# A change to a kernel

A Trainium2 kernel in raw Bass. Each change is traced through the code before it is run; then its result is given, and at the end why.

## The inputs

From the reference program:

~~~python
kernel_name = 'mk_recurrent_d1_jaxref_r4_dbd21a'
_drawn_inputs = setup_inputs
def setup_inputs(seed: int=0):
    np.random.seed(seed)
    _w = jnp.asarray
    def _L0_attn_setup():
        import jax, jax.numpy as jnp
        import numpy as np
        K_FACTOR = 0.5
        key = jax.random.key(seed)
        k1, k2, k3, k4 = jax.random.split(key, 4)
        B, S, H, I = (1, 512, 1024, 2752)
        x = jax.random.normal(k1, (B, S, H), dtype=jnp.float32)
        w_gate = jax.random.normal(k2, (I, H), dtype=jnp.float32) * 0.02
        w_up = jax.random.normal(k3, (I, H), dtype=jnp.float32) * 0.02
        w_down = jax.random.normal(k4, (H, I), dtype=jnp.float32) * 0.02
        return {'x': x, 'w_gate': w_gate, 'w_up': w_up, 'w_down': w_down}
    _L0_attn_in = _L0_attn_setup()
    def _L0_ffn_setup():
        import jax, jax.numpy as jnp
        import numpy as np
        D = 1024
        F = 2752
        B, S = (4, 512)
        key = jax.random.key(seed)
        k_x, k_g, k_u, k_d = jax.random.split(key, 4)
        scale = 0.02
        return {'x': jax.random.normal(k_x, (B, S, D), dtype=jnp.float32), 'W_gate': jax.random.normal(k_g, (F, D), dtype=jnp.float32) * scale, 'W_up': jax.random.normal(k_u, (F, D), dtype=jnp.float32) * scale, 'W_down': jax.random.normal(k_d, (D, F), dtype=jnp.float32) * scale}
    _L0_ffn_in = _L0_ffn_setup()
    _d = {'L0_attn_x': _L0_attn_in['x'], 'L0_attn_w_gate': _L0_attn_in['w_gate'], 'L0_attn_w_up': _L0_attn_in['w_up'], 'L0_attn_w_down': _L0_attn_in['w_down'], 'L0_ffn_W_gate': _L0_ffn_in['W_gate'], 'L0_ffn_W_up': _L0_ffn_in['W_up'], 'L0_ffn_W_down': _L0_ffn_in['W_down']}
    _x0 = _d['L0_attn_x']
    _d['L0_attn_x'] = jax.random.normal(jax.random.fold_in(jax.random.key(seed), 1), (4, 512, 1024), dtype=_x0.dtype)
    del _x0
    return _d
def setup_inputs(seed=0):
    import zlib
    import numpy as np
    out = dict(_drawn_inputs(seed))
    spreads = {}
    factors = {}
    for name, (base, spread) in spreads.items():
        noise = np.random.default_rng([zlib.crc32(name.encode()), seed]).standard_normal(out[name].shape)
        drawn = base * np.exp(spread * noise) if base else spread * noise
        out[name] = jnp.asarray(drawn.astype(out[name].dtype))
    for name, factor in factors.items():
        out[name] = (out[name] * factor).astype(out[name].dtype)
    return out
~~~

## The kernel

This version passes the check below. Parts that the changes do not touch are left out, as marked.

~~~python
from contextlib import ExitStack
import concourse.bass as bass
from concourse import mybir
F32 = mybir.dt.float32
F32R = mybir.dt.float32r
U32 = mybir.dt.uint32
I16 = mybir.dt.int16
BF16 = mybir.dt.bfloat16
ALU = mybir.AluOpType
ACT = mybir.ActivationFunctionType
P = 128
TOKENS = 2048
H = 1024
I = 2752
K_ZERO = int(0.5 * I)
EPS = 1e-5
TB = 512
NB = TOKENS // TB
NT = TB // P
KC = H // P
SLAB = 512
NS = I // SLAB
REST = I - NS * SLAB
SLABS = NS + 1
NJ = -(-I // P)
TAIL = I - (NJ - 1) * P
RING = 4
AHEAD = RING - 1
# ... lines 29 to 32 left out
REST0 = NS * KC
# ... lines 34 to 36 left out
ROUNDS = 31
# ... lines 38 to 41 left out
ROUNDS_FIRST = 2
TWO_AFTER = (1, 4, 6, 9, 11, 14, 16, 19)
ROUNDS_AFTER = []
for chunk in range(PAIRS * GROUPS):
    first = ROUNDS_AFTER[-1].stop if chunk else ROUNDS_FIRST
    ROUNDS_AFTER.append(range(first, first + (2 if chunk in TWO_AFTER else 1)))
ROUNDS_B = ROUNDS_AFTER[-1].stop
LOWS_ROUND = 5
LOWS_CHECK = 7
LOWS_MASKS = ((8, 9, 10, 10, 11, 11), (12, 14, 14, 14, 15, 15), (17, 18, 18, 19, 19, 20), (21, 22, 22, 22, 22, 22))
TURN_FIRST = 10
SQUARE = 32
SQUARES_STEP = 10
# ... lines 55 to 62 stand in the diff
X_SQUARES_AT = 9
X_SQUARES_STEP = 11
X_PARTS_AT = 15
LAST = 3
assert OUT_POOL == NT - 1
assert TILES % RING == 0 and B0 % RING == 0 and BD0 % RING == 0 and AD0 % RING == 2
assert 2 * TAIL == P and NJ == PAIRS * GROUPS + 2 and NJ == 4 * LOOP4 + 6
assert ROUNDS_B + 1 == ROUNDS and LOWS_MASKS[-1][-1] == NJ
assert AD0 % RING == RING - 2
assert TURN_FIRST - AHEAD >= -(-16 * NT // SQUARES_STEP)
assert 4 * REST * 4 <= 4 * H and I % 2 == 0 and TOKENS % TB == 0
STAGES = 4
# ... lines 75 to 85 left out
def stage_at(m):
    s = (m - 3) // 2
    return s if m % 2 == 1 and 0 <= s < NJ else None
# ... lines 89 to 92 left out
def build(nc, x, w_a, w_rest, w_b, w_tail, wd_b, wd_a, out):
# ... lines 94 to 97 left out
    with ExitStack() as ctx:
# ... lines 99 to 109 left out
        xnT = at("xnT", [KC, 2, TB], F32R, xn_at)
# ... lines 111 to 115 left out
        prods = at("prods", [NT, I], F32, take(NT * I * 4))
        x_feat = prods[:, :, H:2 * H].rearrange("p t (k n) -> p t k n", k=KC // NT)
        hid_at = take(NJ * TB * 4)
        hid_buf = at("hid_buf", [NJ * TB], F32, hid_at)
        hid_b = hid_buf[:, :].rearrange("p (j n) -> p j n", j=NJ)
        silu_g = hid_buf[:, 0:NT * H].rearrange("p (t h) -> p t h", t=NT)
        x_res = hid_buf[:, NT * H:2 * NT * H].rearrange("p (t h) -> p t h", t=NT)
        ring_at = take(RING * 2 * H * 4)
        w_split = [at(f"w_split{q}", [2, H], F32R, ring_at + q * 8 * H) for q in range(RING)]
        w_hi = [w_split[q][:, 0, :] for q in range(RING)]
        w_lo = [w_split[q][:, 1, :] for q in range(RING)]
        w_raw = [at(f"w_raw{q}", [H], F32, ring_at + q * 8 * H + 4 * H) for q in range(RING)]
        w_stage = [at(f"w_stage{q}", [2, H], F32R, hid_at + q * 8 * H) for q in range(STAGES)]
        w_stage_raw = [at(f"w_stage_raw{q}", [H], F32, hid_at + q * 8 * H + 4 * H) for q in range(STAGES)]
        ranks = at("ranks", [I], I16, take(2 * I))
        signs_row = at("signs_row", [I], BF16, take(2 * I))
        signs_up = at("signs_up", [2, I], BF16, xn_at + KC // 2 * 2 * TB * 4)
        signs = [signs_row[:, :], signs_up[:, 0, :], signs_up[:, 1, :], signs_row[:, :]]
        ident = at("ident", [P], F32, take(4 * P))
        def small(name, shape, dt=F32):
            n = 4
            for s in shape:
                n *= s
            return at(name, shape, dt, take(n))
        stats = small("stats", [NT, 2, 6])
        mean_var = small("mean_var", [NT, 2])
        var = small("var", [NT])
# ... lines 143 to 148 stand in the diff
        accept = small("accept", [NT], U32)
        ones = small("ones", [NT], U32)
        counts = small("counts", [NT])
        limits = small("limits", [NT])
        sign_sum = small("sign_sum", [NT])
        need2 = small("need2", [1])
# ... lines 155 to 160 stand in the diff
        hi_ready = sem("hi_ready")
        lo_ready = sem("lo_ready")
        stage_landed = [sem(f"stage_landed{q}") for q in range(STAGES)]
        stage_hi = sem("stage_hi")
        stage_lo = sem("stage_lo")
# ... lines 166 to 168 left out
        ln_step = sem("ln_step")
        xn_normed = sem("xn_normed")
        xn_shift = sem("xn_shift")
        xn_scaled = sem("xn_scaled")
        xn_turned = sem("xn_turned")
        xn_squares = sem("xn_squares")
        xn_hi = sem("xn_hi")
        xn_ready = sem("xn_ready")
# ... lines 177 to 207 left out
        def _(sp):
            sp.sem_inc(tiles_done, RING)
# ... lines 210 to 220 left out
            def load(b, m):
                q, w = m % RING, width(m)
                sp.wait_ge(tiles_done, b * TILES + m + 1)
# ... lines 224 to 227 left out
                if is_split(b, m):
                    sp.dma_start(w_raw[q][:, 0:w], raw_source(m)).then_inc(landed[q], 16)
# ... lines 230 to 234 left out
            def spill(m):
                q, w = m % RING, width(m)
                sp.wait_ge(lo_ready, splits_before(0, m) + 1)
# ... lines 238 to 245 left out
            def load_x(b, t):
                sp.dma_start(prods[:, t, 0:H], x_v[b][:, t, :]).then_inc(x_landed[t], 16)
            def between(b, m):
                if b > 0 and m == RING:
                    store(b - 1)
                if AD0 + 4 <= m < AD0 + 4 + NT and b < NB - 1:
                    load_x(b + 1, m - AD0 - 4)
                if AD0 + 4 + NT <= m < AD0 + 4 + 2 * NT:
                    t = m - AD0 - 4 - NT
                    sp.dma_start(x_res[:, t, :], x_v[b][:, t, :]).then_inc(xres_landed[t], 16)
            def store(b):
                for t in range(NT):
                    if t < OUT_POOL:
                        sp.wait_ge(out_ready, b * OUT_POOL + (t + 1))
# ... lines 260 to 270 stand in the diff
                        spill(TILES - 2 + m)
                    if b == 0 and stage_at(m - 1) is not None:
                        spill_stage(stage_at(m - 1))
                    if b == 0 and stage_at(m + 2) is not None:
                        load_stage(stage_at(m + 2))
# ... lines 276 to 282 left out
            for half in range(2):
                cols = slice(half * TB, (half + 1) * TB)
                sp.wait_ge(out_last, (NB - 1) * (NT - OUT_POOL) + (half + 2))
                sp.dma_start(out_v[NB - 1][:, NT - 1, cols], x_res[:, NT - 1, cols]).then_inc(stored, 16)
            sp.wait_ge(stored, 16 * (NT * NB + 1) + 16)
        @block.tensor
        def _(pe):
            def run(b, last_block):
                def weights(m, i=0):
                    if is_split(b, m):
                        pe.wait_ge(lo_ready, i * RING + (splits_before(b, m) + 1))
                    else:
                        pe.wait_ge(landed[m % RING], (b * TURNS + i + m // RING) * 16 + 16)
                def down_tile(t, q, s, first=False, last=False, halves=range(2)):
                    hi = hid_ring[:, s, 0, t * P:(t + 1) * P]
                    lo = hid_ring[:, s, 1, t * P:(t + 1) * P]
                    passes = ((hi, w_hi[q]),) if last else ((hi, w_hi[q]), (hi, w_lo[q]), (lo, w_hi[q]))
                    for n, (h, w) in enumerate(passes):
                        for half in halves:
                            ins = pe.matmul(ps[:, 2 * t + half, :], h, w[:, half * TB:(half + 1) * TB],
                                            start=(first and n == 0), stop=last)
                    return ins
                def down_rows(q, s):
                    for t in range(NT):
                        for half in range(2):
                            part = slice(half * TAIL, (half + 1) * TAIL)
                            pe.matmul(ps[:, 2 * t + half, :], hid_ring[part, s, half, t * P:(t + 1) * P],
                                      w_lo[q][part, half * TB:(half + 1) * TB], start=False, stop=False)
                def down(m, hid_n, q, s, i=0, first=False, order=range(NT), bank_free=None):
                    weights(m, i)
                    pe.wait_ge(hid_lo, hid_n + 1)
                    for t in order:
                        for semaphore, value in bank_free(t) if bank_free else ():
                            pe.wait_ge(semaphore, value)
                        ins = down_tile(t, q, s, first)
                    ins.then_inc(tiles_done, 1)
                def down_last(at, hid_n, mm, turn):
# ... lines 320 to 323 left out
                    for t in range(NT - 1):
                        for j in range(NJ - LAST, NJ):
                            ins = down_tile(t, (at + j) % RING, (j + turn) % RING, last=(j == NJ - 1))
                        ins.then_inc(mm, 1)
                    for half in range(2):
                        for j in range(NJ - LAST, NJ):
                            ins = down_tile(NT - 1, (at + j) % RING, (j + turn) % RING, last=(j == NJ - 1), halves=(half,))
                            if half == 1:
                                ins.then_inc(tiles_done, 1)
                        if half == 0:
                            ins.then_inc(mm, 1)
                def down_rest(at, hid_at, mm, turn):
                    for j in range(1, RING):
                        down(at + j, b * (2 * NJ) + hid_at + j, (at + j) % RING, (j + turn) % RING)
                    with pe.Fori(1, LOOP4) as i:
                        for r in range(RING):
                            down(at + r, b * (2 * NJ) + i * RING + (hid_at + r), (at + r) % RING, (r + turn) % RING, i)
                    by_tile = last_block and at == AD0
                    for j in range(LOOP4 * RING, NJ - (LAST if by_tile else 2)):
                        down(at + j, b * (2 * NJ) + hid_at + j, (at + j) % RING, (j + turn) % RING)
                    if by_tile:
                        down_last(at, b * (2 * NJ) + hid_at, mm, turn)
                    else:
                        down(at + (NJ - 2), b * (2 * NJ) + hid_at + (NJ - 2), at % RING, turn)
                        weights(at + (NJ - 1))
                        pe.wait_ge(hid_lo, b * (2 * NJ) + hid_at + NJ)
                        down_rows((at + 1) % RING, (turn + 1) % RING)
                        for t in range(NT):
                            ins = down_tile(t, (at + 1) % RING, (turn + 1) % RING, last=True)
                            ins.then_inc(mm if t < NT - 1 else tiles_done, 1)
# ... lines 354 to 375 stand in the diff
                            pe.wait_ge(ad_free, b * NT + (t + 1))
                        hi = xnT[:, k, 0, t * P:(t + 1) * P]
# ... lines 378 to 392 stand in the diff
                                   b * (SLABS * NT) + s * NT).then_inc(tiles_done, 1)
                for k in range(KC):
                    if k % 2 == 0:
                        weights(REST0 + k // 2)
                    at_col = k % 2 * 2 * REST
                    ins = a_products(k, k // 2 % RING, slice(at_col, at_col + 2 * REST), None, b * (SLABS * NT) + NS * NT)
                    if k % 2 == 1:
                        ins.then_inc(tiles_done, 1)
                def b_tile(q, bank, chunks, first, last):
                    for n, k in enumerate(chunks):
                        hi = w_hi[q][:, n * P:(n + 1) * P]
                        lo = w_lo[q][:, n * P:(n + 1) * P]
                        pe.matmul(ps[:, bank, :], hi, xnT[:, k, 0, :], start=(first and n == 0), stop=False)
                        pe.matmul(ps[:, bank, :], hi, xnT[:, k, 1, :], start=False, stop=False)
                        ins = pe.matmul(ps[:, bank, :], lo, xnT[:, k, 0, :], start=False, stop=(last and k == KC - 1))
                    ins.then_inc(tiles_done, 1)
                def b_chunk(i, c, tail=False):
                    pe.wait_ge(b_free, b * NJ + i * PAIRS + (c + 1))
                    pe.wait_ge(a_free, b * (SLABS * NT) + (SLABS * NT + c + 1))
                    for u in range(2):
                        m = B0 + 2 * c + u
                        weights(m, i * 2)
                        if tail:
                            b_tile(m % RING, 2 * c, range(u * KC // 2, (u + 1) * KC // 2), u == 0, u == 1)
# ... lines 417 to 436 left out
        def _(act):
            def hi(b, m):
                if m < TILES and is_split(b, m):
                    q, w = m % RING, width(m)
                    act.wait_ge(landed[q], (b * TURNS + m // RING) * 16 + 16)
                    act.activation(w_hi[q][:, 0:w], w_raw[q][:, 0:w], ACT.Copy).then_inc(hi_ready, 1)
            def hi_stage(s):
                act.wait_ge(stage_landed[s % STAGES], 16 * (s // STAGES) + 16)
                act.activation(w_stage[s % STAGES][:, 0, :], w_stage_raw[s % STAGES][:, :], ACT.Copy).then_inc(stage_hi, 1)
            def xn_high(n):
                k = K_ORDER[n]
                act.activation(xnT[:, k, 0, :], x_feat[:, k // 2, k % 2, :], ACT.Copy).then_inc(xn_hi, 1)
            def run(b, first_block):
                def hid_split(dst, src, rows=P):
                    if rows == TAIL:
                        act.activation(hid_ring[TAIL:P, dst, 1, :], src[0:TAIL], ACT.Copy)
                    act.activation(hid_ring[0:rows, dst, 0, :], src[0:rows], ACT.Copy).then_inc(hid_hi, 1)
                def count(n):
                    act.wait_ge(cand_ready, b * (ROUNDS + 1) + n + 1)
                    for t in range(DVE_ROWS, NT):
                        if t > DVE_ROWS:
                            act.wait_ge(act_counted, b * (ROUNDS * ACT_ROWS) + n * ACT_ROWS + (t - DVE_ROWS))
# ... lines 459 to 474 stand in the diff
                    last_tile = b * TILES + (s * KC + (KC - 1) if s < NS else B0 - 1)
                    if t < NT - 1:
                        act.wait_ge(a_mm, b * (SLABS * (NT - 1)) + s * (NT - 1) + (t + 1))
                    else:
                        act.wait_ge(tiles_done, last_tile + 1 + RING)
                    act.activation(keys[:, t, s * SLAB:s * SLAB + wide], ps[:, 2 * t, 0:wide], ACT.Silu).then_inc(a_silu, 1)
                for m in range(AHEAD, B0 + AHEAD):
                    done = m - AHEAD
                    if done < REST0 and done % KC == KC - 1:
                        for t in range(NT):
                            silu_a(done // KC, t, SLAB)
                    elif done == B0 - 1:
                        for t in range(NT):
# ... lines 488 to 494 stand in the diff
                    if first_block and c % PAIRS == 0 and c // PAIRS < STAGES:
                        slot = c // PAIRS
                        act.wait_ge(stage_spilled[slot], 16 * len(range(slot, NJ, STAGES)))
                    act.activation(hid_b[0:rows, c, :], ps[0:rows, 2 * (c % PAIRS), :], ACT.Silu).then_inc(b_silu, 1)
                for n in range(ROUNDS_FIRST):
                    count(n)
                    if n == 0:
                        hi(b, B0 + 3)
                for c, rounds in enumerate(ROUNDS_AFTER):
                    silu_b(c)
                    hi(b, B0 + 2 * c + 4)
                    if c == 0:
                        hi(b, B0 + 5)
                    for n in rounds:
                        count(n)
                        if n == rounds.start and c > 0:
                            hi(b, B0 + 2 * c + 5)
                silu_b(NJ - 2)
                for j in range(AHEAD):
                    if j == 0:
                        act.wait_ge(tiles_done, b * TILES + (BD0 - 1 + RING))
                        act.wait_ge(b_free, b * NJ + (PAIRS + AHEAD))
# ... lines 517 to 527 left out
                for j in range(NJ):
                    if j + AHEAD < NJ:
                        if j > 0:
                            act.wait_ge(tiles_done, b * TILES + (BD0 + j + RING))
# ... lines 532 to 541 left out
                def silu_g_of(t):
                    if t < NT - 1:
                        act.wait_ge(bd_mm, b * (NT - 1) + (t + 1))
                    else:
                        act.wait_ge(tiles_done, b * TILES + (AD0 + RING))
                    act.activation(silu_g[:, t, :], ps[:, 2 * t:2 * t + 2, :], ACT.Silu).then_inc(g_ready, 1)
# ... lines 548 to 550 left out
                act.wait_ge(tiles_done, b * TILES + (AD0 - 2 + RING))
# ... lines 552 to 557 left out
                for j in range(NJ):
                    if j + AHEAD == TURN_FIRST:
                        hi(b, AD0 + j + AHEAD)
                    if j + AHEAD < NJ:
                        act.wait_ge(tiles_done, b * TILES + (AD0 + j + RING))
# ... lines 563 to 570 left out
                if b < NB - 1:
                    for n, j in ((4, NJ - 4), (5, NJ - 3)):
                        act.wait_ge(tiles_done, b * TILES + (AD0 + j + 1 + RING))
# ... lines 574 to 576 left out
                    act.wait_ge(tiles_done, b * TILES + (TILES + RING))
# ... lines 578 to 584 left out
        def _(pool):
            pool.memset(ident[:, :], 0.0).then_inc(ident_ready, 1)
            pool.wait_ge(ident_ready, 1)
            pool.affine_select(out=ident[:, :], in_=ident[:, :], compare_op=ALU.not_equal, fill=1.0, base=0,
                               pattern=[[-1, P]], channel_multiplier=1).then_inc(ident_ready, 1)
            def low(b, m):
# ... lines 591 to 594 left out
                elif AD0 + AHEAD <= m < TILES:
                    pool.wait_ge(hid_lo, NJ + (m - AD0) + 1)
                pool.wait_ge(hi_ready, splits_before(b, m) + 1)
                pool.tensor_tensor(w_lo[q][:, 0:w], w_raw[q][:, 0:w], w_hi[q][:, 0:w].bitcast(F32),
                                   ALU.subtract).then_inc(lo_ready, 1)
            def low_stage(s):
                stage = w_stage[s % STAGES]
                pool.wait_ge(stage_hi, s + 1)
                pool.tensor_tensor(stage[:, 1, :], w_stage_raw[s % STAGES][:, :], stage[:, 0, :].bitcast(F32),
                                   ALU.subtract).then_inc(stage_lo, 1)
# ... lines 605 to 618 stand in the diff
                for t in range(OUT_POOL if b < NB - 1 else OUT_POOL - 1):
                    pool.wait_ge(xres_landed[t], b * 16 + 16)
                    pool.wait_ge(ad_free, b * NT + (NT + t + 1))
                    pool.tensor_tensor(x_res[:, t, :], x_res[:, t, :], silu_g[:, t, :], ALU.add).then_inc(out_ready, 1)
        @block.vector
        def _(dve):
            dve.memset(need2[:, :], 0.0).then_inc(consts, 1)
            dve.memset(ones[:, :], 1)
            dve.memset(limits[:, 0:DVE_ROWS], K_ZERO - 0.5)
            dve.memset(limits[:, DVE_ROWS:NT], 2 * K_ZERO - I - 0.5).then_inc(consts, 1)
            dve.sem_inc(a_free, NT)
            dve.sem_inc(b_free, PAIRS)
            dve.sem_inc(ad_free, NT)
# ... lines 632 to 681 stand in the diff
                at_token = t * P + rows
                return dve.transpose(x_feat[cols:cols + SQUARE, :, :, at_token:at_token + SQUARE], src)
            def last_outputs(b, t):
                dve.wait_ge(xres_landed[t], b * 16 + 16)
                dve.wait_ge(ad_free, b * NT + (NT + t + 1))
                dve.tensor_tensor(x_res[:, t, :], x_res[:, t, :], silu_g[:, t, :], ALU.add).then_inc(out_last, 1)
            def run(b, last_block):
                def search_round(n):
                    dve.wait_ge(cand_ready, b * (ROUNDS + 1) + n + 1)
                    done = b * (ROUNDS * ROUND_STEPS) + n * ROUND_STEPS
                    for t in range(DVE_ROWS):
                        if t > 0:
                            dve.wait_ge(sel_step, done + t)
                        dve.tensor_scalar(ranks[:, :], keys[:, t, :], cand_f[:, t:t + 1], 0.0, ALU.is_lt, ALU.add,
                                          accum_out=counts[:, t:t + 1]).then_inc(sel_step, 1)
                    dve.wait_ge(sel_step, done + DVE_ROWS)
                    dve.wait_ge(act_counted, b * (ROUNDS * ACT_ROWS) + n * ACT_ROWS + ACT_ROWS)
                    dve.tensor_tensor(accept[:, :], counts[:, :], limits[:, :], ALU.is_le).then_inc(sel_step, 1)
                    dve.wait_ge(sel_step, done + (DVE_ROWS + 1))
                    dve.tensor_scalar(bit[:, :], bit[:, :], 1, None, ALU.logical_shift_right).then_inc(sel_step, 1)
                    dve.copy_predicated(found[:, :], accept[:, :], cand[:, :]).then_inc(sel_step, 1)
                    dve.wait_ge(sel_step, done + ROUND_STEPS)
                    dve.tensor_tensor(cand[:, :], found[:, :], bit[:, :], ALU.bitwise_or).then_inc(cand_ready, 1)
                def hid_lo_part(s, src, n, last=False):
                    dve.wait_ge(hid_hi, n + 1)
                    if last:
                        dve.tensor_tensor(hid_ring[TAIL:P, s, 0, :], src[0:TAIL], hid_ring[0:TAIL, s, 0, :].bitcast(F32),
# ... lines 709 to 718 stand in the diff
                def prod_keys(s, wide):
                    cols = slice(s * SLAB, s * SLAB + wide)
                    bank, up = (1, 0) if s < NS else (0, REST)
                    for t in range(NT):
                        dve.wait_ge(a_silu, b * (SLABS * NT) + s * NT + (t + 1))
                        dve.tensor_tensor(prods[:, t, cols], ps[:, 2 * t + bank, up:up + wide], keys[:, t, cols], ALU.mult).then_inc(a_free, 1)
                    dve.wait_ge(a_free, b * (SLABS * NT) + s * NT + 2 * NT)
                    for t in range(NT):
                        dve.tensor_scalar(key_bits[:, t, cols], key_bits[:, t, cols], 0x7FFFFFFF, None, ALU.bitwise_and).then_inc(a_key, 1)
                for s in range(SLABS):
                    prod_keys(s, SLAB if s < NS else REST)
# ... lines 730 to 735 left out
                def product_b(c):
                    pair = c % PAIRS
                    dve.wait_ge(b_silu, b * NJ + (c + 1))
                    dve.wait_ge(tiles_done, b * TILES + (B0 + 2 * c + 2 + RING))
                    chunk = hid_b[:, c, :]
                    if c == NJ - 1:
                        dve.tensor_tensor(chunk[0:TAIL], ps[TAIL:P, 2 * pair, :], chunk[0:TAIL], ALU.mult).then_inc(b_free, 1)
                    else:
                        dve.tensor_tensor(chunk, ps[:, 2 * pair + 1, :], chunk, ALU.mult).then_inc(b_free, 1)
# ... lines 745 to 757 left out
                def check_found():
                    dve.tensor_tensor(cand[:, :], found[:, :], ones[:, :], ALU.add).then_inc(chk_step, 1)
# ... lines 760 to 768 left out
                def mask_ties(t):
# ... lines 770 to 775 left out
                    dve.tensor_tensor_scan(ranks[:, :], ranks[:, :], ranks[:, :], 0.0, ALU.add, ALU.add).then_inc(tie_step, 1)
                def mask_prods(t):
                    base = b * (5 * NT) + 5 * t
                    dve.wait_ge(tie_step, base + 2)
                    dve.scalar_tensor_tensor(out=need2[:, :], in0=ranks[:, I - 1:I], scalar=0.5, in1=sign_sum[:, t:t + 1],
                                             op0=ALU.mult, op1=ALU.subtract).then_inc(tie_step, 1)
# ... lines 782 to 789 left out
                    dve.tensor_tensor(prods[:, t, 0:I], prods[:, t, 0:I], ranks[:, :], ALU.mult).then_inc(masked, 1)
# ... lines 791 to 796 left out
                def turn_first(t, rows, cols):
                    src = prods[rows:rows + SQUARE, t, 0:TURN_FIRST * P].rearrange("p (c f) -> p c f", f=P)[:, :, cols:cols + SQUARE]
                    return dve.transpose(hid_a[cols:cols + SQUARE, 0:TURN_FIRST, t * P + rows:t * P + rows + SQUARE], src)
                def turn_others(t, rows, cols):
                    chunks, at, end = (NJ - TURN_FIRST, TAIL, I) if cols < TAIL else (NJ - 1 - TURN_FIRST, 0, (NJ - 1) * P)
                    src = prods[rows:rows + SQUARE, t, TURN_FIRST * P - at:end].rearrange("p (c f) -> p c f", f=P)
                    src = src[:, :, at + cols:at + cols + SQUARE]
# ... lines 804 to 812 left out
                for t in range(NT):
# ... lines 814 to 820 left out
                    for quarter in range(4):
                        for rows, cols in squares[4 * quarter:4 * quarter + 4]:
                            ins = turn_first(t, rows, cols)
                        if quarter < 3:
                            lows_to(LOWS_MASKS[t][2 + quarter])
                    if t == NT - 1:
                        ins.then_inc(ha_first, 1)
                    lows_to(LOWS_MASKS[t][5])
                for c in range(AHEAD):
                    hid_lo_part((AD0 + c) % RING, hid_a[:, c, :], b * (2 * NJ) + (NJ + c))
                all_squares = [(t, rows, cols) for t in range(NT) for rows, cols in squares]
                for j in range(NJ - AHEAD):
                    hid_lo_part((AD0 + j + AHEAD) % RING, hid_a[:, j + AHEAD, :], b * (2 * NJ) + (NJ + j + AHEAD), j + AHEAD == NJ - 1)
                    for square in all_squares[j * SQUARES_STEP:(j + 1) * SQUARES_STEP]:
                        ins = turn_others(*square)
                        if square == all_squares[-1]:
                            ins.then_inc(ha_squares, 1)
# ... lines 838 to 849 stand in the diff
                                ins.then_inc(xn_squares, 1)
                        if j > X_PARTS_AT:
                            xn_low(b + 1, j - X_PARTS_AT - 1)
                if not last_block:
                    for n in range(NJ - 1 - AHEAD - X_PARTS_AT, 6):
                        xn_low(b + 1, n)
                for t in range(NT - 1 if last_block else NT):
                    if t < NT - 1:
                        dve.wait_ge(ad_mm, b * (NT - 1) + (t + 1))
                    else:
                        dve.wait_ge(tiles_done, b * TILES + (TILES + RING))
                    dve.wait_ge(g_ready, b * NT + (t + 1))
# ... lines 862 to 874 stand in the diff
            dve.wait_ge(g_ready, NB * NT)
            dve.wait_ge(xres_landed[t], NB * 16)
            for half in range(2):
                cols = slice(half * TB, (half + 1) * TB)
                if half == 0:
                    dve.wait_ge(ad_mm, NB * (NT - 1) + 1)
                else:
                    dve.wait_ge(tiles_done, NB * TILES + RING)
                dve.tensor_tensor(silu_g[:, t, cols], ps[:, 2 * t + half, :], silu_g[:, t, cols], ALU.mult).then_inc(ad_free, 1)
                dve.wait_ge(ad_free, NB * NT + (NT + half))
                dve.tensor_tensor(x_res[:, t, cols], x_res[:, t, cols], silu_g[:, t, cols], ALU.add).then_inc(out_last, 1)
def kernel(L0_attn_x, L0_attn_w_gate, L0_attn_w_up, L0_attn_w_down, L0_ffn_W_gate, L0_ffn_W_up, L0_ffn_W_down):
# ... lines 887 to 889 left out
    x = np.ascontiguousarray(np.asarray(L0_attn_x).reshape(TOKENS, H))
    gate_up = [np.asarray(w) for w in (L0_attn_w_gate, L0_attn_w_up)]
    whole = [w[:NS * SLAB].reshape(NS, SLAB, KC, P).transpose(0, 2, 3, 1) for w in gate_up]
    w_a = np.ascontiguousarray(np.concatenate(whole, axis=3)).reshape(REST0, P, 2 * SLAB)
    rest = [w[NS * SLAB:].reshape(REST, KC // 2, 2, P).transpose(1, 3, 2, 0) for w in gate_up]
    w_rest = np.ascontiguousarray(np.stack(rest, axis=3)).reshape(KC // 2, P, 4 * REST)
    gate_up = [np.asarray(w) for w in (L0_ffn_W_gate, L0_ffn_W_up)]
    whole = [w[:(NJ - 1) * P].reshape(NJ - 1, P, KC, P).transpose(0, 3, 2, 1) for w in gate_up]
    w_b = np.ascontiguousarray(np.stack(whole, axis=1)).reshape(B_TILES - 2, P, H)
# ... lines 899 to 911 left out
~~~

## The check

Each version is built for the chip and then run in the instruction-level simulator with its race detector on. The run must end, and the outputs must be finite and agree with the reference within bounds. A version can fail by a data race, a semaphore race, a deadlock, NaN or inf, wrong values, a read of memory that it has not written, or a refusal by the build. The simulator fills memory that was never written with NaN and refuses most reads of bytes that still belong to an earlier tile. The race detector takes semaphore waits and drains, with what follows from them, as order. Queue order serves between TensorE's matmuls and transposes, except in the row-tile case below; on another engine it does not order a compute instruction's write after an earlier compute instruction's read, whatever the distance. It also counts as data races, when nothing orders them, two engines on one PSUM bank and 32-partition quadrant, reads included; two matmuls from different row tiles of one tiling mode into one bank and quadrant; and two Pool instructions in which different Q7 cores both read or both write the same 16 partitions, the cores being counted from each operand's start partition. A wait on an engine's compute instruction covers its earlier compute instructions. Most reads of SBUF or PSUM bytes last written under another tensor's name are refused, padding included.

## Change 1, to the kernel above

~~~diff
--- before.py
+++ after.py
@@ -55,8 +55,10 @@
 SIGNS_AT = (1, 1, 3, 6)
 LOOP4 = NJ // 4 - 1
 OUT_POOL = 3
-ACT_NORM = 2
-WARM = 84
+WARM = 64
+STAGE = NT // 2
+FIRST_TILES = RING
+X_BANK = 2 * STAGE
 K_ORDER = (4, 5, 6, 7, 0, 1, 2, 3)
 STATS_AT = 6
 NORM_AT = 8
@@ -143,6 +145,7 @@
         rstd = small("rstd", [NT])
         newton = small("newton", [NT])
         shift = small("shift", [NT])
+        eps = small("eps", [NT])
         found = small("found", [NT], U32)
         bit = small("bit", [NT], U32)
         cand = small("cand", [NT], U32)
@@ -155,6 +158,9 @@
         found_f = found[:, :].bitcast(F32)
         cand_f = cand[:, :].bitcast(F32)
         ps = ctx.enter_context(nc.psum_tensor("ps", [P, 8, TB], F32))
+        mean_var_2 = ps[:, X_BANK, 0:2 * STAGE].rearrange("p (t v) -> p t v", v=2)
+        var_2 = ps[:, X_BANK, 16:16 + STAGE]
+        newton_2 = ps[:, X_BANK, 32:32 + STAGE]
         landed = [sem(f"landed{q}") for q in range(RING)]
         spilled = [sem(f"spilled{q}") for q in range(RING)]
         tiles_done = sem("tiles_done")
@@ -260,11 +266,14 @@
                     else:
                         sp.wait_ge(out_last, b * (NT - OUT_POOL) + (t - OUT_POOL + 1))
                     sp.dma_start(out_v[b][:, t, :], x_res[:, t, :]).then_inc(stored, 16)
-            for t in range(NT):
+            for t in range(STAGE):
                 load_x(0, t)
             for b in range(NB):
                 for m in range(TILES):
                     load(b, m)
+                    if b == 0 and m == 0:
+                        for t in range(STAGE, NT):
+                            load_x(0, t)
                     if b == 0 and m >= 2 and is_spilled(m - 2):
                         spill(m - 2)
                     elif b == 1 and m < 2:
@@ -354,22 +363,58 @@
                 if b == 0:
                     for n in range(WARM):
                         pe.transpose(ps[:, KC - 1, n % NT * P:(n % NT + 1) * P], ident[:, :], ident[:, :])
-                    tiles = (2, 3, 0, 1)
-                    for half in range(2):
-                        for t in tiles:
-                            if t >= ACT_NORM:
-                                pe.wait_ge(xn_normed, half * (NT - ACT_NORM) + (t - ACT_NORM + 1))
-                            elif half == 0:
-                                pe.wait_ge(xn_scaled, t + 1)
-                            for n in range(half * (KC // 2), (half + 1) * (KC // 2)):
-                                k = K_ORDER[n]
-                                ins = pe.transpose(ps[:, n, t * P:(t + 1) * P], prods[:, t, k * P:(k + 1) * P], ident[:, :])
-                                if t == tiles[-1]:
-                                    ins.then_inc(xn_turned, 1)
+                def turn_x(stage):
+                    for n, k in enumerate(K_ORDER):
+                        bank, at_col = X_BANK + n // 2, n % 2 * STAGE * P
+                        for i in range(STAGE):
+                            t = stage * STAGE + i
+                            if stage == 0 and n % (KC // 2) == 0:
+                                if t == 0 and n == 0:
+                                    pe.wait_ge(xn_scaled, 1)
+                                else:
+                                    pe.wait_ge(xn_normed, 1 if n == 0 else 3)
+                            ins = pe.transpose(ps[:, bank, at_col + i * P:at_col + (i + 1) * P], prods[:, t, k * P:(k + 1) * P], ident[:, :])
+                        ins.then_inc(xn_turned, 1)
+                def a_first(n):
+                    k = K_ORDER[n]
+                    pe.wait_ge(xn_ready, n + 1)
+                    pe.wait_ge(hi_ready, n + 1)
+                    for t in range(STAGE):
+                        for side in range(2):
+                            for part in range(2):
+                                pe.matmul(ps[:, 2 * t + side, :], xnT[:, k, part, t * P:(t + 1) * P],
+                                          w_hi[n][:, side * SLAB:(side + 1) * SLAB], start=(n == 0 and part == 0), stop=False)
+                        if n == FIRST_TILES - 1 and t == 0:
+                            pe.wait_ge(xn_scaled, 1 + STAGE)
+                            pe.wait_ge(xn_ready, KC)
+                            turn_x(1)
+                    pe.wait_ge(lo_ready, n + 1)
+                    for t in range(STAGE):
+                        for side in range(2):
+                            pe.matmul(ps[:, 2 * t + side, :], xnT[:, k, 0, t * P:(t + 1) * P],
+                                      w_lo[n][:, side * SLAB:(side + 1) * SLAB], start=False, stop=False)
+                def a_second(n):
+                    k = K_ORDER[n]
+                    pe.wait_ge(xn_ready, KC + (n + 1))
+                    for t in range(STAGE, NT):
+                        if n == 0:
+                            pe.wait_ge(xn_ready, KC + 4 * (t - STAGE + 1))
+                        for side in range(2):
+                            cols = slice(side * SLAB, (side + 1) * SLAB)
+                            for part, w in ((0, w_hi[n]), (0, w_lo[n]), (1, w_hi[n])):
+                                ins = pe.matmul(ps[:, 2 * t + side, :], xnT[:, k, part, t * P:(t + 1) * P], w[:, cols],
+                                                start=(n == 0 and part == 0 and w is w_hi[n]), stop=False)
+                    ins.then_inc(tiles_done, 1)
+                if b == 0:
+                    turn_x(0)
+                    for n in range(FIRST_TILES):
+                        a_first(n)
+                    for n in range(FIRST_TILES):
+                        a_second(n)
                 def a_products(n, q, gate, up, first_of_slab):
                     wide = gate.stop - gate.start
                     k, first, last = K_ORDER[n], n == 0, n == KC - 1
-                    pe.wait_ge(xn_ready, b * KC + (n + 1))
+                    pe.wait_ge(xn_ready, (b + 1) * KC + (n + 1))
                     for t in range(NT):
                         if first:
                             pe.wait_ge(a_free, first_of_slab + (t + 1))
@@ -378,15 +423,18 @@
                         lo = xnT[:, k, 1, t * P:(t + 1) * P]
                         sides = ((2 * t, gate),) if up is None else ((2 * t, gate), (2 * t + 1, up))
                         for bank, cols in sides:
-                            if first and b == 0:
-                                pe.wait_ge(xn_ready, bank + 1)
                             pe.matmul(ps[:, bank, 0:wide], hi, w_hi[q][:, cols], start=first, stop=False)
                             pe.matmul(ps[:, bank, 0:wide], hi, w_lo[q][:, cols], start=False, stop=False)
+                        for bank, cols in sides:
                             ins = pe.matmul(ps[:, bank, 0:wide], lo, w_hi[q][:, cols], start=False, stop=last)
                         if last and t < NT - 1:
                             ins.then_inc(a_mm, 1)
                     return ins
-                with pe.Fori(0, NS) as s:
+                if b == 0:
+                    for n in range(FIRST_TILES, KC):
+                        weights(n)
+                        a_products(n, n % RING, slice(0, SLAB), slice(SLAB, 2 * SLAB), 0).then_inc(tiles_done, 1)
+                with pe.Fori(1 if b == 0 else 0, NS) as s:
                     for k in range(KC):
                         weights(k, s * (KC // RING))
                         a_products(k, k % RING, slice(0, SLAB), slice(SLAB, 2 * SLAB),
@@ -459,16 +507,28 @@
                         act.activation(signs_row[:, :], keys[:, t, :], ACT.Sign, bias=cand_f[:, t:t + 1], scale=-1.0,
                                        accum_out=counts[:, t:t + 1]).then_inc(act_counted, 1)
                 if first_block:
-                    for m in range(AHEAD - 1):
+                    def x_high(stage, n):
+                        k, tokens = K_ORDER[n], slice(stage * STAGE * P, (stage + 1) * STAGE * P)
+                        act.wait_ge(xn_turned, stage * KC + (n + 1))
+                        act.activation(xnT[:, k, 0, tokens], ps[:, X_BANK + n // 2, n % 2 * STAGE * P:(n % 2 + 1) * STAGE * P],
+                                       ACT.Copy).then_inc(xn_hi, 1)
+                    def x_norm(t, cols):
+                        act.activation(prods[:, t, cols], prods[:, t, cols], ACT.Identity, bias=shift[:, t:t + 1],
+                                       scale=rstd[:, t:t + 1]).then_inc(xn_scaled, 1)
+                    hi(b, 0)
+                    act.wait_ge(xn_shift, 1)
+                    x_norm(0, slice(H // 2, H))
+                    for n in range(KC):
+                        x_high(0, n)
+                        if n == KC // 2 - 1:
+                            hi(b, 1)
+                    for m in range(2, FIRST_TILES):
                         hi(b, m)
-                    act.wait_ge(xn_shift, 1)
-                    for t in range(ACT_NORM):
-                        act.activation(prods[:, t, 0:H], prods[:, t, 0:H], ACT.Identity, bias=shift[:, t:t + 1],
-                                       scale=rstd[:, t:t + 1]).then_inc(xn_scaled, 1)
-                    for n, k in enumerate(K_ORDER):
-                        act.wait_ge(xn_turned, n + 1)
-                        act.activation(xnT[:, k, 0, :], ps[:, n, :], ACT.Copy).then_inc(xn_hi, 1)
-                    hi(b, AHEAD - 1)
+                    act.wait_ge(xn_shift, 2)
+                    for t in range(STAGE, NT):
+                        x_norm(t, slice(0, H))
+                    for n in range(KC):
+                        x_high(1, n)
                 if not first_block:
                     hi(b, AHEAD - 1)
                 def silu_a(s, t, wide):
@@ -488,7 +548,8 @@
                             silu_a(NS, t, REST)
                     if first_block and stage_at(m) is not None:
                         hi_stage(stage_at(m))
-                    hi(b, m)
+                    if not first_block or m >= FIRST_TILES:
+                        hi(b, m)
                 act.wait_ge(stored, b * (16 * NT) + 16)
                 def silu_b(c, rows=P, tiles=1):
                     act.wait_ge(tiles_done, b * TILES + (B0 + 2 * c + tiles + RING))
@@ -605,14 +666,15 @@
             for b in range(NB):
                 for m in range(TILES):
                     if b == 0 and m == 0:
-                        pool.wait_ge(lo_ready, 1)
-                        continue
+                        pool.wait_ge(xn_normed, 3)
                     if b == 0 and m == AD0:
                         pool.wait_ge(masked, NT)
-                    if b == 0 and stage_at(m) is not None:
+                    if b == 0 and stage_at(m) is not None and m >= FIRST_TILES:
                         low_stage(stage_at(m))
                     if is_split(b, m) and (b == 0 or m >= AHEAD - 1):
                         low(b, m)
+                    if b == 0 and m == FIRST_TILES - 1:
+                        low_stage(0)
                 if b < NB - 1:
                     for m in range(AHEAD - 1):
                         low(b + 1, m)
@@ -632,50 +694,54 @@
             dve.sem_inc(signs_used, 1)
             dve.wait_ge(consts, 2)
             NORM_STEPS = 4 + 9
-            def norm_stats(n, t):
+            def norm_stats(n, t, last):
                 dve.wait_ge(x_landed[t], n * 16 + 16)
                 for h in range(2):
                     ins = dve.bn_stats(stats[:, t, h, :], prods[:, t, h * TB:(h + 1) * TB])
-                if t == NT - 1:
+                if last:
                     ins.then_inc(ln_step, 1)
-            def norm_rstd(n):
+            def norm_rstd(turn, tiles, mean_var, var, newton):
                 done = [1]
-                dve.wait_ge(ln_step, n * NORM_STEPS + 1)
+                dve.wait_ge(ln_step, turn * NORM_STEPS + 1)
                 def step(ins):
                     done[0] += 1
                     ins.then_inc(ln_step, 1)
-                    dve.wait_ge(ln_step, n * NORM_STEPS + done[0])
-                dve.memset(var[:, :], EPS)
-                for t in range(NT):
-                    ins = dve.bn_aggr(mean_var[:, t, :], stats[:, t, :, :])
+                    dve.wait_ge(ln_step, turn * NORM_STEPS + done[0])
+                dve.memset(eps[:, :], EPS)
+                for n, t in enumerate(range(tiles.start, tiles.stop)):
+                    ins = dve.bn_aggr(mean_var[:, n, :], stats[:, t, :, :])
                 step(ins)
-                step(dve.tensor_tensor(var[:, :], mean_var[:, :, 1], var[:, :], ALU.add))
-                step(dve.tensor_scalar(rstd[:, :].bitcast(U32), var[:, :].bitcast(U32), -0.5, float(0x5F3759DF), ALU.mult, ALU.add))
-                for turn in range(3):
-                    step(dve.scalar_tensor_tensor(out=newton[:, :], in0=rstd[:, :], scalar=-0.5, in1=var[:, :], op0=ALU.mult, op1=ALU.mult))
-                    step(dve.tensor_tensor(newton[:, :], newton[:, :], rstd[:, :], ALU.mult))
-                    ins = dve.scalar_tensor_tensor(out=rstd[:, :], in0=newton[:, :], scalar=1.5, in1=rstd[:, :], op0=ALU.add, op1=ALU.mult)
-                    if turn < 2:
+                step(dve.tensor_tensor(var, mean_var[:, :, 1], eps[:, 0:tiles.stop - tiles.start], ALU.add))
+                rstd_t = rstd[:, tiles]
+                step(dve.tensor_scalar(rstd_t.bitcast(U32), var.bitcast(U32), -0.5, float(0x5F3759DF), ALU.mult, ALU.add))
+                for newton_step in range(3):
+                    step(dve.scalar_tensor_tensor(out=newton, in0=rstd_t, scalar=-0.5, in1=var, op0=ALU.mult, op1=ALU.mult))
+                    step(dve.tensor_tensor(newton, newton, rstd_t, ALU.mult))
+                    ins = dve.scalar_tensor_tensor(out=rstd_t, in0=newton, scalar=1.5, in1=rstd_t, op0=ALU.add, op1=ALU.mult)
+                    if newton_step < 2:
                         step(ins)
                 ins.then_inc(ln_step, 1)
                 assert done[0] + 1 == NORM_STEPS
-            def norm_shift():
-                dve.wait_ge(ln_step, NORM_STEPS)
-                dve.scalar_tensor_tensor(out=shift[:, :], in0=rstd[:, :], scalar=-1.0, in1=mean_var[:, :, 0],
+            def norm_shift(turn, tiles, mean_var):
+                dve.wait_ge(ln_step, turn * NORM_STEPS + NORM_STEPS)
+                dve.scalar_tensor_tensor(out=shift[:, tiles], in0=rstd[:, tiles], scalar=-1.0, in1=mean_var[:, :, 0],
                                          op0=ALU.mult, op1=ALU.mult).then_inc(xn_shift, 1)
-            def norm_apply(n, tiles=range(NT)):
-                dve.wait_ge(ln_step, n * NORM_STEPS + NORM_STEPS)
-                for half in (slice(H // 2, H), slice(0, H // 2)):
-                    for t in tiles:
-                        dve.tensor_scalar(prods[:, t, half], prods[:, t, half], mean_var[:, t, 0:1], rstd[:, t:t + 1],
-                                          ALU.subtract, ALU.mult).then_inc(xn_normed, 1)
+            def norm_apply(t, half):
+                cols = slice(half * TB, (half + 1) * TB)
+                dve.tensor_scalar(prods[:, t, cols], prods[:, t, cols], mean_var[:, t, 0:1], rstd[:, t:t + 1],
+                                  ALU.subtract, ALU.mult).then_inc(xn_normed, 1)
+            def x_low(stage, n):
+                k, tokens = K_ORDER[n], slice(stage * STAGE * P, (stage + 1) * STAGE * P)
+                dve.wait_ge(xn_hi, stage * KC + (n + 1))
+                dve.tensor_tensor(xnT[:, k, 1, tokens], ps[:, X_BANK + n // 2, n % 2 * STAGE * P:(n % 2 + 1) * STAGE * P],
+                                  xnT[:, k, 0, tokens].bitcast(F32), ALU.subtract).then_inc(xn_ready, 1)
             ROUND_STEPS = DVE_ROWS + 3
             CHECK_STEPS = ACT_ROWS + 2
-            def xn_low(b, n, src=None):
+            def xn_low(b, n):
                 k = K_ORDER[n]
-                dve.wait_ge(xn_hi, b * KC + (n + 1))
-                dve.tensor_tensor(xnT[:, k, 1, :], x_feat[:, k // 2, k % 2, :] if src is None else src,
-                                  xnT[:, k, 0, :].bitcast(F32), ALU.subtract).then_inc(xn_ready, 1)
+                dve.wait_ge(xn_hi, (b + 1) * KC + (n + 1))
+                dve.tensor_tensor(xnT[:, k, 1, :], x_feat[:, k // 2, k % 2, :], xnT[:, k, 0, :].bitcast(F32),
+                                  ALU.subtract).then_inc(xn_ready, 1)
             x_squares = [(t, rows, cols) for t in range(NT) for rows in range(0, P, SQUARE) for cols in range(0, P, SQUARE)]
             def turn_x_squares(t, rows, cols):
                 src = prods[rows:rows + SQUARE, t, 0:H].rearrange("p (t k f) -> p t k f", t=NT, k=KC // NT)[:, :, :, cols:cols + SQUARE]
@@ -709,10 +775,7 @@
                                           ALU.subtract).then_inc(hid_lo, 1)
                     else:
                         dve.tensor_tensor(hid_ring[:, s, 1, :], src, hid_ring[:, s, 0, :].bitcast(F32), ALU.subtract).then_inc(hid_lo, 1)
-                if b == 0:
-                    for n in range(KC):
-                        xn_low(0, n, ps[:, n, :])
-                else:
+                if b > 0:
                     for n in (6, 7):
                         xn_low(b, n)
                     last_outputs(b - 1, OUT_POOL)
@@ -838,12 +901,15 @@
                     if not last_block:
                         if STATS_AT <= j < STATS_AT + 2:
                             for t in (2 * (j - STATS_AT), 2 * (j - STATS_AT) + 1):
-                                norm_stats(b + 1, t)
+                                norm_stats(b + 1, t, t == NT - 1)
                             if j == STATS_AT + 1:
-                                norm_rstd(b + 1)
+                                norm_rstd(b + 2, slice(0, NT), mean_var[:, :, :], var[:, :], newton[:, :])
                         elif j == NORM_AT:
-                            norm_apply(b + 1)
-                            dve.wait_ge(xn_normed, 2 * (NT - ACT_NORM) + (b + 1) * (2 * NT))
+                            dve.wait_ge(ln_step, (b + 3) * NORM_STEPS)
+                            for half in (1, 0):
+                                for t in range(NT):
+                                    norm_apply(t, half)
+                            dve.wait_ge(xn_normed, 3 + (b + 1) * (2 * NT))
                         for square in x_squares[max(0, j - X_SQUARES_AT) * X_SQUARES_STEP:max(0, j - X_SQUARES_AT + 1) * X_SQUARES_STEP]:
                             ins = turn_x_squares(*square)
                             if square == x_squares[-1]:
@@ -862,13 +928,25 @@
                     dve.tensor_tensor(silu_g[:, t, :], ps[:, 2 * t:2 * t + 2, :], silu_g[:, t, :], ALU.mult).then_inc(ad_free, 1)
                     if last_block and t == OUT_POOL - 1:
                         last_outputs(b, t)
-            for t in range(NT):
-                norm_stats(0, t)
-            norm_rstd(0)
-            norm_shift()
-            norm_apply(0, range(ACT_NORM, NT))
-            dve.wait_ge(hi_ready, 1)
-            dve.tensor_tensor(w_lo[0], w_raw[0][:, :], w_hi[0].bitcast(F32), ALU.subtract).then_inc(lo_ready, 1)
+            tiles = slice(0, STAGE)
+            for t in range(STAGE):
+                norm_stats(0, t, t == STAGE - 1)
+            norm_rstd(0, tiles, mean_var[:, tiles, :], var[:, tiles], newton[:, tiles])
+            norm_shift(0, tiles, mean_var[:, tiles, :])
+            for t, half in ((1, 1), (1, 0), (0, 0)):
+                norm_apply(t, half)
+            for n in range(KC // 2):
+                x_low(0, n)
+            tiles = slice(STAGE, NT)
+            for t in range(STAGE, NT):
+                norm_stats(0, t, t == NT - 1)
+            dve.wait_ge(xn_ready, KC // 2)
+            norm_rstd(1, tiles, mean_var_2, var_2, newton_2)
+            norm_shift(1, tiles, mean_var_2)
+            for n in range(KC // 2, KC):
+                x_low(0, n)
+            for n in range(KC):
+                x_low(1, n)
             for b in range(NB):
                 run(b, b == NB - 1)
             t = NT - 1
~~~

### Trace

1. The hunks, in order.
- Constants: `ACT_NORM` is removed. `WARM = 64`, `STAGE = 2`, `FIRST_TILES = 4` and `X_BANK = 4` are set.
- A new SBUF tensor `eps` takes 16 bytes a partition.
- `mean_var_2`, `var_2` and `newton_2` are views of PSUM bank 4, columns 0-3, 16-17 and 32-33.
- SP loads x tiles 0 and 1 first, and tiles 2 and 3 after `load(0, 0)`.
- PE: `turn_x(stage)` writes banks 4-7. `a_first` uses banks 0-3 and `a_second` banks 4-7. `a_products` waits shift by KC, and block 0 starts its slab loop at 1.
- ACT: `x_high`, `x_norm` and a new order of `hi`. `hi` is skipped for m < 4 in block 0.
- Pool: it waits for `xn_normed` 3, makes w_lo for tile 0 itself, and runs `low_stage(0)` after tile 3.
- DVE: the norm functions take tile slices. `x_low` is new, and the prologue runs in two stages.

2. Semaphore counts for x. `xn_normed` rises to 3 in the order t=1 upper half, t=1 lower half, t=0 lower half. PE in `turn_x(0)` waits `xn_scaled` 1 for t=0 n=0, `xn_normed` 1 for t=1 n=0, then 3 at n=4. K_ORDER gives chunks 4-7 first (the upper half, columns 512-1023), then 0-3. Tile 0's upper half is ACT's `x_norm(0, slice(H // 2, H))`, and its lower half is the third `norm_apply`. All reads of `prods` by stage 0 therefore follow their writers. For block b+1 the wait `3 + (b + 1) * (2 * NT)` is 11 for b=0, which equals 3 plus eight applies.

3. `xn_hi` and `xn_ready` each reach 16 in the prologue, KC per stage. The later waits use `(b + 1) * KC + (n + 1)`: block 0 needs up to 16 and block 1 begins at 17. These agree. `ln_step` turns are 0 and 1 in the prologue, then `b + 2`. The apply for b=0 waits `(b + 3) * NORM_STEPS` = 39 after three turns of 13. That agrees.

4. Can the new start hang? Pool needs `xn_normed` 3 and `hi_ready` 1, which ACT gives with `hi(b, 0)` before its first x wait. `lo_ready` 2 is fed by `hi(b, 1)` after four `x_high`. `a_first(3)` needs `hi_ready` 4, given by `hi` 2 and 3. Inside it PE waits `xn_scaled` 3 and `xn_ready` 8. ACT raises the first after `xn_shift` 2, which DVE raises after `xn_ready` 4. No cycle appears. `load(0, 4)` waits `tiles_done` 5, which is the RING seed plus `a_second(0)`. `low_stage(0)` comes after low of tile 3 and waits for `hi_stage(0)`, which ACT reaches at m=3 after its `x_high(1, n)`.

5. Operands of the second norm. `var_2` and `newton_2` are fp32 PSUM writes, so the write-dtype rule is met. Each instruction has at most one PSUM tensor: `newton, newton, rstd_t` has newton in PSUM and rstd in SBUF, and `in0=rstd_t, in1=var` likewise. `bn_aggr` reads SBUF `stats`. These are legal. `eps` is written by its memset before the aggregation step, and the add follows `step(ins)`'s wait. DVE starts this after `xn_ready` 4, so the stage 0 data of banks 4 and 5 has been read by both engines. ACT's remaining reads are banks 6 and 7. PE returns to bank 4 only in `turn_x(1)`, after `xn_scaled` 3 and so after `norm_shift`. This access closes.

6. `a_second` against stage 1 reads. For n=0, t=2 writes banks 4 and 5 after `xn_ready` 12, which means `x_low(1, 0..3)` are done and so are the ACT copies they waited for. t=3 writes banks 6 and 7 after 16. This closes with `KC + 4 * (t - STAGE + 1)`.

7. The banks shared by two chunks in `turn_x`. The line is `bank, at_col = X_BANK + n // 2, n % 2 * STAGE * P`. n=0 uses bank 4 columns 0-255 and n=1 uses bank 4 columns 256-511. n=2 and n=3 share bank 5, n=6 and n=7 share bank 7. Each n ends with `ins.then_inc(xn_turned, 1)`. ACT waits `xn_turned, stage * KC + (n + 1)`, so for n=0 it waits for 1 and reads bank 4 columns 0-255. Is PE's n=1 write held from that read? PE waits only where `n % (KC // 2) == 0`, so at n=1 it writes bank 4 at once. ACT's wait of 1 covers only n=0, and PE has no wait on `xn_hi` there. The ACT read and the PE write are in one bank and all four quadrants, with nothing between them. The columns are disjoint, but the Trainium skill's PSUM page says a collision goes by bank and quadrant, not by address.

8. The same banks between ACT and DVE. After `x_high(0, 0)` raises `xn_hi` to 1, DVE's `x_low(0, 0)` reads bank 4 columns 0-255. ACT goes on to `x_high(0, 1)`, gated by `xn_turned` 2 only, and reads bank 4 columns 256-511. DVE's wait `xn_hi >= 1` does not cover that read, and ACT does not wait for `xn_ready`. Two engines thus read one bank unordered. The removed code put chunk n alone in bank n, so PE's n+1 and ACT's n+1 lay in another bank.

9. Does stage 1 or a late chunk escape? For stage 1, `turn_x(1)` has no waits inside, so ACT's read for n=6 after `xn_turned` 15 meets PE's n=7 in bank 7. In stage 0, n=4 waits `xn_normed` 3, but n=5 has no wait and shares bank 6 with n=4. Every even n is exposed.

10. Remaining places. `a_products` regrouping leaves each bank's start on its first matmul and `stop` on the lo pass, so sums are unchanged. In `a_first`, `start` is set at n=0 part 0 per bank, and each bank has one group. `turn_x(1)` writes banks 4-7 and does not touch banks 0-3.

11. Weighing. Semaphore counts, start order and operand rules close. What stays open is the shared bank: PE writing chunk n+1 while ACT reads chunk n, and ACT reading n+1 while DVE reads n. The accesses are unordered on every schedule, and the race detector counts them, reads included. The forecast is a data race on PSUM bank 4 at the first chunks of stage 0, before any value is compared.

Verdict before the run: it fails with a data race (chance of passing: 4 in 100).

### Result

The version failed with a data race.

~~~text
PsumBankConflict: PSUM bank conflict (core 0): Activation READ(ps) and the earlier PE WRITE(ps) both use PSUM bank 4, partitions 0-31, and nothing orders them: the earlier instruction is PE instruction #68 and engine Activation is only synchronized with PE instructions through #66.
Prior Instruction I-1594 :  PE Matmult out=[dt.float32@ps_set+2432:[[4096, 128], [1, 128]]] in=[dt.float32@ident_73_set:[[128, 128], [1, 128]], dt.float32@prods_52_set+3392:[[11008, 128], [1, 128]]] start_tensor_calc=True stop_tensor_calc=True is_transpose=True tile_size=(128, 128) tile_position=(0, 0)  update:S[xn_turned]++1
Current Instruction I-7696 : ACT Activation wait:S[xn_turned]>=1 out=[dt.float32r@xnT_49_set+4096:[[8192, 128], [1, 256]]] in=[dt.float32@ps_set+2048:[[4096, 128], [1, 256]], 0, 1, 0] func=ActivationFunctionType.Copy  update:S[xn_hi]++1
~~~

## Trying a fix

Steps 7 and 8 found it: PE #68 is chunk 1's second transpose (offset 2432, bank 4), while ACT's `xn_turned>=1` covers only #66. ACT must wait for both chunks of a bank, and DVE for both of ACT's copies, in each stage.

~~~diff
--- before.py
+++ after.py
@@ -510,5 +510,5 @@
                     def x_high(stage, n):
                         k, tokens = K_ORDER[n], slice(stage * STAGE * P, (stage + 1) * STAGE * P)
-                        act.wait_ge(xn_turned, stage * KC + (n + 1))
+                        act.wait_ge(xn_turned, stage * KC + (n // 2 * 2 + 2))
                         act.activation(xnT[:, k, 0, tokens], ps[:, X_BANK + n // 2, n % 2 * STAGE * P:(n % 2 + 1) * STAGE * P],
                                        ACT.Copy).then_inc(xn_hi, 1)
@@ -733,5 +733,5 @@
             def x_low(stage, n):
                 k, tokens = K_ORDER[n], slice(stage * STAGE * P, (stage + 1) * STAGE * P)
-                dve.wait_ge(xn_hi, stage * KC + (n + 1))
+                dve.wait_ge(xn_hi, stage * KC + (n // 2 * 2 + 2))
                 dve.tensor_tensor(xnT[:, k, 1, tokens], ps[:, X_BANK + n // 2, n % 2 * STAGE * P:(n % 2 + 1) * STAGE * P],
                                   xnT[:, k, 0, tokens].bitcast(F32), ALU.subtract).then_inc(xn_ready, 1)
~~~

Each bank now passes whole from PE to ACT to DVE, in both stages. The second norm and `turn_x(1)` already wait for `xn_ready`, which now covers both chunks. The waits ask for 2, 4, 6, 8 and then 10 to 16, all raised without needing the held reader, so no cycle arises: `hi(b, 1)` needs only chunks 0-3. What remains is a fault behind the first one, likely in a left-out count; passing is more probable. Chance of passing: 86 in 100.

The patched version passed the check.

The run confirms that whole-bank hand-offs cure the fault: ACT starts a bank after both its chunks, DVE after both of ACT's copies. Given up is the overlap inside one bank: ACT no longer reads a chunk while PE writes its neighbour, nor DVE while ACT reads the neighbour. The staged start stays. The DVE line was not tested alone, and the patched version was not run on a chip.

## Why change 1 failed

The deciding rule is the check's: accesses by two engines to one PSUM bank and 32-partition quadrant need an order, reads included, even on disjoint columns. Before the change each chunk had a bank of its own, so one wait per chunk was enough.

A chip could show the fault too: the Trainium skill's PSUM page says that overlapping accesses of this kind raise `PSUM_COLLISION`, with reads mostly wrong.

The trace in hindsight. Step 7 decided it, and it holds.

Step 1 is false at "the norm functions take tile slices": `norm_rstd` and `norm_shift` take them, while `norm_stats` and `norm_apply` take one tile index `t`.

Step 5 is false at "Each instruction has at most one PSUM tensor": in `scalar_tensor_tensor(out=newton, in0=rstd_t, scalar=-0.5, in1=var` both `newton_2` and `var_2` are in PSUM, two tensors. The limit is one PSUM tensor input, and that is kept.

The message names one conflict only, so it does not show step 8's second fault, ACT against DVE in one bank. The patched version orders that pair as well.

To carry over. When a change packs two pipelined chunks into one PSUM bank and 32-partition quadrant, check that the engine that writes the second is ordered with another engine that reads the first, and that two reading engines are ordered too: disjoint columns do not separate them.
